# A change to a kernel

A Trainium2 kernel in raw Bass. Each change is traced through the code before it is run; then its result is given, and at the end why.

## The inputs

The reference program's inputs, by name, type and shape:

~~~text
L0_attn_x: float32 [16, 512, 128]
L0_attn_Wq: float32 [16, 64, 128]
L0_attn_bq: float32 [16, 64]
L0_attn_Wk: float32 [16, 64, 128]
L0_attn_bk: float32 [16, 64]
L0_attn_Wv: float32 [16, 64, 128]
L0_attn_bv: float32 [16, 64]
L0_attn_proj: float32 [1024, 128]
L0_ffn_W: float32 [128, 128]
L0_ffn_Wp: float32 [32, 128]
L0_ffn_bp: float32 [32]
L0_ffn_sim: float32 [32, 4]
L0_ffn_temp: float32 [1]
L0_ffn_Wd0: float32 [1, 128]
L0_ffn_Wu0: float32 [128, 1]
L0_ffn_Wd1: float32 [2, 128]
L0_ffn_Wu1: float32 [128, 2]
L0_ffn_Wd2: float32 [4, 128]
L0_ffn_Wu2: float32 [128, 4]
L0_ffn_Wd3: float32 [8, 128]
L0_ffn_Wu3: float32 [128, 8]
~~~

## The kernel

This version passes the check below. Parts that the changes do not touch are left out, as marked.

~~~python
from contextlib import ExitStack
import concourse.bass as bass
from concourse import mybir
F32 = mybir.dt.float32
F32R = mybir.dt.float32r
ALU = mybir.AluOpType
ACT = mybir.ActivationFunctionType
AX_X = mybir.AxisListType.X
P = 128
NBATCH, S, E = 16, 512, 128
H, DH = 16, 64
NPAIR = H // 2
NBLK = S // P
RANKS = (1, 2, 4, 8)
NEXP = len(RANKS)
RMAX = max(RANKS)
PROJ = 32
PARTS, PART = 3, NEXP * RMAX
GATED = PARTS * PART
NRD = PROJ + PART
LN_EPS = 1e-5
CLAMP_MAX = 4.605170185988092
L2_EPS = 1e-12
L2_EPS_SQ = 1e-24
INV_SCALE = 1.0 / DH ** 0.5
MASKED = -1e30
HUGE = 3e38
UNITS = NPAIR * NBLK
OCT = 8
NOCT = H // OCT
OCT_PAIRS = OCT // 2
OCT_STEPS = OCT_PAIRS * NBLK
ROWS = S // H
LAG_T = 3
LAG_PV = (9, 9)
LAG_Z = 10
LAG_OUT = ((27, 31, 35, 39), (25, 27, 31, 35))
NROT = 4
JOBS = {}
LEAD = {"k": NBLK, "q": NBLK + 1}
for _p in range(NPAIR):
    for _kind in LEAD:
        JOBS[(NBLK * _p - LEAD[_kind]) % UNITS] = (_kind, _p)
JOBS[5] = ("router", 0)
JOBS[25] = ("xt", 0)
JOBS[26] = ("gated", 0)
V_STEPS = (29, 30, 2, 6, 10, 14, 18, 21)
for _n, _s in enumerate(V_STEPS):
    JOBS[_s] = ("v", _n)
AHEAD = (25, 27, 28, 29, 30, 31)
MOVED_STEPS = sorted(_s for _s in JOBS if JOBS[_s][0] in LEAD)
KEY_AHEAD = max(_s for _s in JOBS if JOBS[_s][0] == "k")
COPIES = {"q": 4, "k": 4}
HI_KINDS = ("q", "k", "xt")
STEP_ROUTER, STEP_GATED = 5, 26
STEP_EVAC, STEP_BASE, STEP_OUT, STEP_FINAL, STEP_LORA = 20, 23, 22, 23, 29
STEPS_STATS, STEP_AGGR, STEP_VAR = (15, 19), 20, 21
STEP_XRES = 28
STEP_PRODUCTS, STEP_UNORM, STEP_EXPERTS = 8, 12, 17
R_CHAIN = 14
R_FIRST = 23
def bank_of(s):
    return s % 2
def count_jobs(s, kinds=None):
    jobs = [j for j in JOBS if bank_of(j) == bank_of(s) and (kinds is None or JOBS[j][0] in kinds)]
    return len([j for j in jobs if j in AHEAD]) + len([j for j in jobs if j <= s]), len(jobs)
class Counts:
    def __init__(self, eng, b):
        self.eng, self.b, self.base = eng, b, {}
    def at(self, per_batch, k):
        if isinstance(self.b, int):
            return self.b * per_batch + k
        if per_batch not in self.base:
            self.base[per_batch] = self.eng.snap(self.b * per_batch)
        return self.base[per_batch] + k if k else self.base[per_batch]
    def fixed(self, value):
        if not isinstance(value, int):
            self.eng.compute_val(value)
        return value
    def head(self, s, h):
        return self.at(2 * UNITS, 2 * s + h + 1)
    def unit(self, s):
        return self.at(UNITS, s + 1)
    def values(self, p, h):
        return self.at(H, 2 * p + h + 1)
    def pair(self, p):
        return self.at(NPAIR, p + 1)
    def moved(self, p):
        per_pair = 16 * (COPIES["q"] + COPIES["k"])
        return self.at(per_pair * NPAIR // 2, per_pair * (p // 2 + 1))
    def oct(self, o):
        return self.at(NOCT, o + 1)
    def job(self, s, back=0):
        n, per_batch = count_jobs(s)
        return self.at(per_batch, n - back * per_batch)
    def hi(self, s, back=0):
        n, per_batch = count_jobs(s, HI_KINDS)
        return self.at(per_batch, n - back * per_batch)
def due(s, lag, every, first, tail):
    n, rest = divmod(s - lag, every)
    return None if rest or (first and n < 0) or (tail and n >= 0) else n
def wait(eng, semaphore, value):
    if not isinstance(value, int) or value > 0:
        eng.wait_ge(semaphore, value)
def own(h):
    return slice(DH * h, DH * h + DH)
def other(h):
    return own(1 - h)
def width(s):
    return P * (s % NBLK + 1)
def build(nc, x, Wq, bq, Wk, bk, Wv, bv, proj, W, Wp, bp, sim, temp, Wd, Wu, out):
    with ExitStack() as ctx:
        def sb(name, shape, dt=F32):
            return ctx.enter_context(nc.sbuf_tensor(name, shape, dt))
        def psum(name):
            return ctx.enter_context(nc.psum_tensor(name, [P, S], F32))
        def sem(name):
            return ctx.enter_context(nc.semaphore(name))
# ... lines 119 to 122 left out
        jobp = [psum(f"jobp{n}") for n in range(2)]
# ... lines 124 to 158 left out
        xt = sb("xt", [P, S])
        xt_hi = sb("xt_hi", [P, S], F32R)
        xt_lo = sb("xt_lo", [P, S], F32R)
        xq_hi = sb("xq_hi", [P, S], F32R)
        xq_lo = sb("xq_lo", [P, S], F32R)
# ... lines 164 to 193 left out
        gated = sb("gated", [P, NBLK, PART])
# ... lines 195 to 226 left out
        ln_chain = sem("ln_chain")
        var_ready = sem("var_ready")
        rstd_ready = sem("rstd_ready")
        xn_ready = sem("xn_ready")
        s_ready = sem("s_ready")
        sm_ready = sem("sm_ready")
        p_ready = sem("p_ready")
        r_ready = sem("r_ready")
        pn_ready = sem("pn_ready")
        t_ready = sem("t_ready")
        pt_ready = [sem(f"pt_ready{h}") for h in range(2)]
        pv_ready = sem("pv_ready")
        z_hi_ready = sem("z_hi_ready")
        z_ready = sem("z_ready")
        o_ready = sem("o_ready")
        y_copied = sem("y_copied")
        y_ready = sem("y_ready")
        final_ready = sem("final_ready")
        job_ready = [sem(f"job_ready{n}") for n in range(2)]
        job_hi = [sem(f"job_hi{n}") for n in range(2)]
        job_done = [sem(f"job_done{n}") for n in range(2)]
        ln_centred = sem("ln_centred")
        products_ready = sem("products_ready")
        unorm_ready = sem("unorm_ready")
        unorm_clamped = sem("unorm_clamped")
        unorm_root = sem("unorm_root")
        lg_ready = sem("lg_ready")
        lg_exp = sem("lg_exp")
        gated_ready = sem("gated_ready")
        r_chain = sem("r_chain")
        def z_views(p):
            both = zp[:].rearrange("p (r c) -> p c r", c=NPAIR)
            o, n = p // OCT_PAIRS % 2, p % OCT_PAIRS
            high, low = (z[:, o, :, 2 * n:2 * n + 2, :].rearrange("p c h r -> p c (h r)") for z in (z_hi, z_lo))
            return high, both, low
        def evens_first(t):
            return t.rearrange("p (i q t) -> p i t q", q=P // 2, t=2)
        def by_parity(t):
            return t.rearrange("p (i t q) -> p i t q", q=P // 2, t=2)
        block = ctx.enter_context(nc.Block())
        n_small = 3 + 2 * NEXP
        @block.sync
        def _(sp):
            def tok(t):
                return t.rearrange("(n p) e -> p n e", p=P)
            sp.dma_start(xin[:], tok(x[0])).then_inc(xin_loaded, 16)
            def load_weights(n, w):
                sp.dma_start(w_in[n], w.rearrange("(c a) d e -> (a d) c e", a=2)).then_inc(w_loaded[n], 16)
# ... lines 275 to 295 left out
            def rows(t, b):
                if isinstance(b, int):
                    return tok(t[b])
                return t[bass.ds(b, 1), :, :].rearrange("o (n p) e -> p (o n) e", p=P)
            def move(c, s):
                kind, n = JOBS[s]
                bank, moved = bank_of(s), qk_moved[n % 2]
                sp.wait_ge(job_hi[bank], c.hi(s))
                for h in range(2):
                    if kind == "q":
# ... lines 306 to 311 left out
                if kind == "q":
                    sp.wait_ge(job_done[bank], c.job(s))
                    for h in range(2):
                        sp.dma_start(q_parts[other(h), h, n % 2, :].bitcast(F32),
                                     q_lo[own(h), n % 2, :].bitcast(F32)).then_inc(moved, 16)
            def batch(b):
                c = Counts(sp, b)
                first, last = b == 0 if isinstance(b, int) else False, b is last_batch
                if not last:
                    sp.wait_ge(xn_ready, c.at(1, 1))
                    sp.dma_start(xin[:], rows(x, b + 1)).then_inc(xin_loaded, 16)
                for s in MOVED_STEPS:
                    if s < STEP_FINAL:
                        move(c, s)
                if not first:
                    sp.wait_ge(final_ready, c.at(1, 0))
                    sp.dma_start(rows(out, b - 1), osb[:]).then_inc(out_stored, 16)
                for s in MOVED_STEPS:
                    if s >= STEP_FINAL and not (last and s in AHEAD):
                        move(c, s)
                    if s == STEP_XRES:
                        if not first:
                            sp.wait_ge(out_stored, c.at(16, 0))
                        sp.dma_start(xres[:], rows(x, b)).then_inc(xres_loaded, 16)
            last_batch = NBATCH - 1
            for s in MOVED_STEPS:
                if s in AHEAD:
                    move(Counts(sp, -1), s)
            batch(0)
            for b in range(1, last_batch):
# ... lines 342 to 347 left out
        def _(pool):
# ... lines 349 to 354 left out
            nc.gpsimd.memset(small_in[:, 1:3, :], 0.0).then_inc(zeroed, 1)
            nc.gpsimd.memset(bv_rows, 0.0).then_inc(zeroed, 1)
            nc.gpsimd.memset(k_low[:].bitcast(F32), 0.0).then_inc(zeroed, 1)
            nc.gpsimd.memset(token_heads, 1.0).then_inc(zeroed, 1)
            nc.gpsimd.memset(late_rows[:], -1.0).then_inc(zeroed, 1)
            for e in range(NEXP):
                nc.gpsimd.memset(ramp[:, :, e:e + 1], float(NEXP - e)).then_inc(zeroed, 1)
            pool.wait_ge(zeroed, 11 + NEXP)
            nc.gpsimd.affine_select(out=ident[:], in_=ident[:], compare_op=ALU.not_equal, fill=1.0,
                                    base=0, pattern=[[-1, P]], channel_multiplier=1).then_inc(consts_ready, 1)
            for odd in range(2):
                pool.wait_ge(consts_ready, 1 + odd)
                diagonal = mask[64 * odd:64 * odd + 64, S - P:S]
                nc.gpsimd.affine_select(out=diagonal, in_=diagonal, compare_op=ALU.is_ge, fill=MASKED,
                                        base=odd, pattern=[[-1, P]], channel_multiplier=2).then_inc(consts_ready, 1)
            def layernorm(c):
                pool.wait_ge(var_ready, c.at(1, 2))
                nc.gpsimd.tensor_tensor(rstd[:], var_eps[:], power[:, 0, :], ALU.pow).then_inc(rstd_ready, 1)
                nc.gpsimd.tensor_tensor(xn[:], xin[:], meanvar[:, :, 0:1].to_broadcast([P, NBLK, E]), ALU.subtract)\
                    .then_inc(ln_centred, 1)
                pool.wait_ge(ln_centred, c.at(1, 2))
                pool.wait_ge(rstd_ready, c.at(1, 2))
                nc.gpsimd.tensor_tensor(xn[:], xn[:], rstd[:].unsqueeze(2).to_broadcast([P, NBLK, E]), ALU.mult)\
                    .then_inc(xn_ready, 1)
            pool.wait_ge(consts_ready, 3)
            layernorm(Counts(pool, -1))
            def rows_from(tile, step, base):
                nc.gpsimd.affine_select(out=tile, in_=tile, compare_op=ALU.is_ge, fill=0.0, base=base,
                                        pattern=[[step, tile.shape[1]]], channel_multiplier=-ROWS * step)\
                    .then_inc(heads_marked, 1)
            rows_from(token_heads, 1, ROWS * GATED)
            pool.wait_ge(heads_marked, 1)
            rows_from(token_heads, -1, ROWS - 1 - ROWS * GATED)
            nc.gpsimd.affine_select(out=late_rows[:], in_=late_rows[:], compare_op=ALU.is_ge, fill=0.0,
                                    base=-(GATED + H), pattern=[[0, 1]], channel_multiplier=1).then_inc(heads_marked, 1)
            pool.wait_ge(heads_marked, 2)
            nc.gpsimd.tensor_tensor(gated_t[:], token_heads[:, 0:S], token_heads[:, S:2 * S], ALU.add)\
                .then_inc(heads_marked, 1)
            pool.wait_ge(heads_marked, 4)
            def pad_low_keys(c, s, setup=False):
                n = JOBS[s][1]
                made = c.fixed(c.job(s))
                scaled = 0 if setup else c.fixed(c.head(s, 1))
                pool.wait_ge(zeroed, 11 + NEXP)
                if not setup:
                    pool.wait_ge(pn_ready, scaled)
                pool.wait_ge(job_done[bank_of(s)], made)
                for h in range(2):
                    nc.gpsimd.tensor_copy(k_low[own(h), h, n % 2, :], k_lo[own(h), :].bitcast(F32))\
                        .then_inc(low_padded, 1)
                pool.wait_ge(low_padded, c.values(n + (NPAIR if s in AHEAD else 0), 1))
            pad_low_keys(Counts(pool, -1), KEY_AHEAD, setup=True)
            pool.wait_ge(proj_loaded, 16)
            nc.gpsimd.tensor_copy(proj_hi[:], projs).then_inc(proj_split, 1)
            pool.wait_ge(proj_split, 1)
            nc.gpsimd.tensor_tensor(proj_lo[:], projs, proj_hi[:].bitcast(F32), ALU.subtract).then_inc(proj_split, 1)
            pool.wait_ge(simsq_ready, 1)
            nc.gpsimd.tensor_tensor(sim_norm[:, 1, :], sim_norm[:, 0, :], power[:, 1, 0:NEXP], ALU.pow)\
                .then_inc(simnorm_ready, 1)
            def normalise(c, s):
                pool.wait_ge(r_ready, c.unit(s))
                for h in range(2):
                    part = prob[:, s % NROT, h, 0:width(s)]
                    scale = rden[:, s % NROT, h:h + 1].to_broadcast([P, width(s)])
                    nc.gpsimd.tensor_tensor(part, part, scale, ALU.mult).then_inc(pn_ready, 1)
            def batch(b, last):
                c = Counts(pool, b)
                for s in range(UNITS):
                    if s == STEP_UNORM:
                        squared = c.fixed(c.at(1, 1))
                        pool.wait_ge(consts_ready, 3)
                        pool.wait_ge(unorm_ready, squared)
                        nc.gpsimd.tensor_scalar(unorm[:, 1, :], unorm[:, 0, :], L2_EPS_SQ, None, ALU.max)\
                            .then_inc(unorm_clamped, 1)
                        pool.wait_ge(unorm_clamped, c.at(1, 1))
                        nc.gpsimd.tensor_tensor(unorm[:, 2, :], unorm[:, 1, :], power[:, 0, :], ALU.pow)\
                            .then_inc(unorm_root, 1)
                    if s == STEP_PRODUCTS:
                        pool.wait_ge(simn_ready, 1)
                        pool.wait_ge(job_done[bank_of(STEP_ROUTER)], c.job(STEP_ROUTER))
                        nc.gpsimd.tensor_tensor(usq[:], u[:], u[:], ALU.mult)
                        nc.gpsimd.tensor_tensor(uprod[:], u[:].unsqueeze(2).to_broadcast([P, NBLK, NEXP, PROJ]),
                                                simn[:].unsqueeze(1).to_broadcast([P, NBLK, NEXP, PROJ]), ALU.mult)\
                            .then_inc(products_ready, 1)
                    normalise(c, s)
                    if s in JOBS and JOBS[s][0] == "k" and not (last and s in AHEAD):
                        pad_low_keys(c, s)
                    if s == STEP_VAR and not last:
                        layernorm(c)
            batch(0, False)
            for b in range(1, NBATCH - 1):
                batch(b, False)
            batch(NBATCH - 1, True)
        @block.scalar
        def _(act):
            def weights(n):
                for bank in (2 * n, 2 * n + 1):
                    act.wait_ge(wbank_ready, bank + 1)
                    nc.scalar.activation(w_hi[n][:, S * (bank % 2):S * (bank % 2) + S], weight_banks[bank][:], ACT.Copy)\
                        .then_inc(w_hi_ready, 1)
            def job(c, s, back=0):
                kind, n = JOBS[s]
                bank = bank_of(s)
                if kind not in HI_KINDS and kind != "v":
                    return
                act.wait_ge(job_ready[bank], c.job(s, back))
                if kind == "v":
                    nc.scalar.activation(v_sb[:, n % NBLK, S * (n // NBLK):S * (n // NBLK) + S], jobp[bank][:], ACT.Copy,
                                         scale=INV_SCALE).then_inc(job_done[bank], 1)
                    return
                if kind == "xt":
                    nc.scalar.activation(xt_hi[:], jobp[bank][:], ACT.Copy)
                    nc.scalar.activation(by_parity(xq_hi[:]), evens_first(jobp[bank][:]), ACT.Copy)
                    nc.scalar.activation(xt[:], jobp[bank][:], ACT.Copy).then_inc(job_hi[bank], 1)
                elif kind == "k":
                    nc.scalar.activation(k_hi[:], jobp[bank][:], ACT.Identity,
                                         bias=bqk[:, NPAIR + n:NPAIR + n + 1]).then_inc(job_hi[bank], 1)
                else:
                    nc.scalar.activation(q_hi[:, n % 2, :], jobp[bank][:], ACT.Identity,
                                         bias=bqk[:, n:n + 1]).then_inc(job_hi[bank], 1)
            def evacuate_z(c, p):
                act.wait_ge(pv_ready, c.values(p, 1))
                if p % OCT_PAIRS == 0:
                    wait(act, o_ready, c.oct(p // OCT_PAIRS - 2))
                nc.scalar.activation(*z_views(p)[0:2], ACT.Copy).then_inc(z_hi_ready, 1)
            def evacuate_sum(c):
                act.wait_ge(o_ready, c.at(NOCT, 0))
                nc.scalar.activation(y_t[:], outp[:], ACT.Copy).then_inc(y_copied, 1)
            def exponentials(c, s):
                for h in range(2):
                    act.wait_ge(sm_ready, c.head(s, h))
                    part = prob[:, s % NROT, h, 0:width(s)]
                    nc.scalar.activation(part, part, ACT.Exp,
                                         bias=nmax[:, s % NROT, h:h + 1], scale=-1.0,
                                         accum_out=den[:, s % NROT, h:h + 1]).then_inc(p_ready, 1)
            def evacuate_pt(c, s):
                act.wait_ge(t_ready, c.head(s, 0))
                i, p = s % NBLK, s // NBLK
                if i == 0:
                    wait(act, pv_ready, c.values(p - 2, 0))
                src = ptp[0][:, 0:width(s)].rearrange("p (j q) -> p j q", q=P)
                nc.scalar.activation(pt[:, p % 2, 0, 0:i + 1, P * i:P * i + P], src, ACT.Copy)\
                    .then_inc(pt_ready[0], 1)
            weights(0)
            weights(1)
            act.wait_ge(bqk_ready, 1)
            for s in AHEAD:
                job(Counts(act, -1), s)
                if JOBS[s][0] == "xt":
                    weights(2)
                if JOBS[s][0] == "k":
                    act.wait_ge(temp_ready, 1)
                    nc.scalar.activation(gate_scale[:], temp_c[:], ACT.Exp).then_inc(gate_scale_ready, 1)
            def step(c, s, first=False, last=False, tail=False):
                p = due(s, LAG_Z, NBLK, first, tail)
                if p is not None:
                    evacuate_z(c, p)
                if not tail:
                    if s - 1 in JOBS and not (last and s - 1 in AHEAD):
                        job(c, s - 1)
                    if s == 0 and not first:
                        job(c, UNITS - 1, back=1)
                    if s == STEP_EXPERTS:
                        act.wait_ge(lg_ready, c.at(1, 1))
                        nc.scalar.activation(lg[:, 3, :, :], lg[:, 2, :, :], ACT.Exp).then_inc(lg_exp, 1)
                unit = due(s, LAG_T, 1, first, tail)
                if unit is not None:
                    evacuate_pt(c, unit)
                if not tail:
                    exponentials(c, s)
                if s == STEP_EVAC and not first:
                    evacuate_sum(c)
            def batch(b, first, last):
                c = Counts(act, b)
                for s in range(UNITS):
                    step(c, s, first, last)
            batch(0, True, False)
            for b in range(1, NBATCH - 1):
                batch(b, False, False)
            batch(NBATCH - 1, False, True)
            c = Counts(act, NBATCH)
            for s in range(STEP_EVAC + 1):
                step(c, s, tail=True)
        @block.vector
        def _(dve):
            def statistics(c, half):
                dve.wait_ge(xin_loaded, c.at(16, 32))
                for n in range(2 * half, 2 * half + 2):
                    last = nc.vector.bn_stats(stats[:, n, :], xin[:, n, :])
                if half == 1:
                    last.then_inc(ln_chain, 1)
            def aggregates(c):
                dve.wait_ge(ln_chain, c.at(2, 3))
                nc.vector.memset(eps[:], LN_EPS)
                for n in range(NBLK):
                    last = nc.vector.bn_aggr(meanvar[:, n, :], stats[:, n, :])
                last.then_inc(ln_chain, 1)
            def variances(c):
                dve.wait_ge(ln_chain, c.at(2, 4))
                nc.vector.tensor_tensor(var_eps[:], meanvar[:, :, 1], eps[:], ALU.add).then_inc(var_ready, 1)
            def job(c, s, back=0):
                kind, n = JOBS[s]
                bank = bank_of(s)
                src = jobp[bank]
                if kind == "v":
                    return
                if kind in HI_KINDS:
                    dve.wait_ge(job_hi[bank], c.hi(s, back))
                else:
                    dve.wait_ge(job_ready[bank], c.job(s, back))
                if kind == "k":
                    done = nc.vector.scalar_tensor_tensor(
                        out=k_lo[:], in0=src[:], scalar=bqk[:, NPAIR + n:NPAIR + n + 1],
                        in1=k_hi[:].bitcast(F32), op0=ALU.add, op1=ALU.subtract)
                elif kind == "q":
                    done = nc.vector.scalar_tensor_tensor(
                        out=q_lo[:, n % 2, :], in0=src[:], scalar=bqk[:, n:n + 1],
                        in1=q_hi[:, n % 2, :].bitcast(F32), op0=ALU.add, op1=ALU.subtract)
                elif kind == "xt":
                    nc.vector.tensor_tensor(xt_lo[:], src[:], xt_hi[:].bitcast(F32), ALU.subtract)
                    done = nc.vector.tensor_tensor(by_parity(xq_lo[:]), evens_first(src[:]),
                                                   by_parity(xq_hi[:].bitcast(F32)), ALU.subtract)
                elif kind == "router":
                    rd = src[:, 0:NBLK * NRD].rearrange("p (n r) -> p n r", r=NRD)
                    nc.vector.tensor_tensor(u[:], rd[:, :, 0:PROJ],
                                            bp_b[:].unsqueeze(1).to_broadcast([P, NBLK, PROJ]), ALU.add)
                    done = nc.vector.tensor_copy(dn[:], rd[:, :, PROJ:NRD])
                else:
                    done = nc.vector.tensor_copy(gated_t[0:GATED, :], src[0:GATED, :])
                done.then_inc(job_done[bank], 1)
            before = Counts(dve, -1)
            for half in range(2):
                statistics(before, half)
            aggregates(before)
            variances(before)
            links = [0]
            def link(ins):
                links[0] += 1
                ins.then_inc(setup_chain, 1)
                dve.wait_ge(setup_chain, links[0])
            def weights(n):
                for bank in (2 * n, 2 * n + 1):
                    dve.wait_ge(w_hi_ready, bank + 1)
                    cols = slice(S * (bank % 2), S * (bank % 2) + S)
                    nc.vector.tensor_tensor(w_lo[n][:, cols], weight_banks[bank][:], w_hi[n][:, cols].bitcast(F32),
                                            ALU.subtract).then_inc(w_lo_ready, 1)
            weights(0)
            dve.wait_ge(bqk_bank_ready, 1)
            nc.vector.tensor_copy(bqk[:], jobp[0][:, 0:2 * NPAIR]).then_inc(bqk_ready, 1)
            weights(1)
            for s in AHEAD:
                job(before, s)
                if JOBS[s][0] == "xt":
                    weights(2)
                    dve.wait_ge(sim_loaded, 32)
# ... lines 610 to 613 left out
            link(nc.vector.tensor_copy(up_parts[:, 1, :], up))
            nc.vector.tensor_tensor(up_parts[:, 2, :], up, up_parts[:, 0, :].bitcast(F32), ALU.subtract)\
                .then_inc(up_ready, 1)
            link(nc.vector.tensor_tensor(sim_sq[:], sim_b[:], sim_b[:], ALU.mult))
            nc.vector.tensor_reduce(sim_norm[:, 0, :], sim_sq[:].rearrange("p a b -> p b a"), AX_X, ALU.add)\
                .then_inc(simsq_ready, 1)
            def rest():
                dve.wait_ge(proj_split, 2)
                dve.wait_ge(small_bank_ready, 1)
                link(nc.vector.tensor_copy(wt_hi[:], zp[:, 0:P]))
                nc.vector.tensor_tensor(wt_lo[:], zp[:, 0:P], wt_hi[:].bitcast(F32), ALU.subtract).then_inc(small_ready, 1)
                nc.vector.tensor_copy(wrd[:], zp[:, P:P + NRD]).then_inc(small_ready, 1)
                nc.vector.tensor_copy(wut[0:GATED, :], zp[0:GATED, 2 * P:3 * P]).then_inc(small_ready, 1)
# ... lines 627 to 634 left out
            def value_bias():
                dve.wait_ge(bias_bank_ready, 1)
                dve.wait_ge(heads_marked, 4)
                link(nc.vector.tensor_copy(bias_hi[GATED:P, :], outp[GATED:P, 0:E]))
                link(nc.vector.scalar_tensor_tensor(
                    out=wut[GATED:P, :], in0=bias_hi[GATED:P, :].bitcast(F32), scalar=late_rows[GATED:P, 0:1],
                    in1=outp[GATED:P, 0:E], op0=ALU.mult, op1=ALU.add))
            def reciprocals(c, s):
                dve.wait_ge(p_ready, c.head(s, 1))
                nc.vector.reciprocal(rden[:, s % NROT, :], den[:, s % NROT, :]).then_inc(r_ready, 1)
            def maximum(c, s):
                cols = width(s)
                for h in range(2):
                    scored, turned = c.fixed(c.head(s, h)), c.fixed(c.head(s - NROT, h))
                    dve.wait_ge(consts_ready, 3)
                    dve.wait_ge(s_ready, scored)
                    wait(dve, t_ready, turned)
                    nc.vector.tensor_tensor_reduce(
                        out=prob[:, s % NROT, h, 0:cols], in0=scores[h][:, 0:cols], in1=mask[:, S - cols:S],
                        scale=-INV_SCALE, scalar=HUGE, op0=ALU.add, op1=ALU.min,
                        accum_out=nmax[:, s % NROT, h:h + 1]).then_inc(sm_ready, 1)
            def evacuate_pt(c, s):
                dve.wait_ge(t_ready, c.head(s, 1))
                i, p = s % NBLK, s // NBLK
                if i == 0:
                    wait(dve, pv_ready, c.values(p - 2, 1))
                src = ptp[1][:, 0:width(s)].rearrange("p (j q) -> p j q", q=P)
                nc.vector.tensor_copy(pt[:, p % 2, 1, 0:i + 1, P * i:P * i + P], src).then_inc(pt_ready[1], 1)
            def low_z(c, p):
                dve.wait_ge(z_hi_ready, c.pair(p))
                high, both, low = z_views(p)
                nc.vector.tensor_tensor(low, both, high.bitcast(F32), ALU.subtract).then_inc(z_ready, 1)
            def final(c):
                dve.wait_ge(y_ready, c.at(1, 0))
                dve.wait_ge(xres_loaded, c.at(16, 0))
                nc.vector.tensor_tensor(osb[:].rearrange("p n e -> p (n e)"), jobp[bank_of(STEP_OUT)][:],
                                        xres[:].rearrange("p n e -> p (n e)"), ALU.add).then_inc(final_ready, 1)
            def router(c, t):
                def prior(n):
                    dve.wait_ge(r_chain, c.at(R_CHAIN, n))
                def over_experts(m):
                    return m.unsqueeze(2).to_broadcast([P, NBLK, NEXP])
                t -= R_FIRST
                logits, shifted, exps, weights, chosen, ranked, first, routed = (lg[:, n, :, :] for n in range(1, 9))
                if t == 0:
                    dve.wait_ge(products_ready, c.at(1, 1))
                    nc.vector.tensor_reduce(unorm[:, 0, :], usq[:], AX_X, ALU.add).then_inc(unorm_ready, 1)
                    nc.vector.tensor_reduce(lg[:, 0, :, :], uprod[:], AX_X, ALU.add).then_inc(r_chain, 1)
                if t == 4:
                    dve.wait_ge(unorm_root, c.at(1, 1))
                    prior(1)
                    nc.vector.tensor_tensor(logits, lg[:, 0, :, :], over_experts(unorm[:, 2, :]), ALU.mult)\
                        .then_inc(r_chain, 1)
                if t == 5:
                    prior(2)
                    nc.vector.tensor_reduce(row[:, 0, :], logits, AX_X, ALU.max).then_inc(r_chain, 1)
                if t == 6:
                    prior(3)
                    nc.vector.tensor_tensor(shifted, logits, over_experts(row[:, 0, :]), ALU.subtract)\
                        .then_inc(lg_ready, 1)
                if t == 13:
                    dve.wait_ge(lg_exp, c.at(1, 1))
                    nc.vector.tensor_reduce(row[:, 1, :], exps, AX_X, ALU.add).then_inc(r_chain, 1)
                if t == 14:
                    prior(4)
                    nc.vector.reciprocal(row[:, 2, :], row[:, 1, :]).then_inc(r_chain, 1)
                if t == 15:
                    prior(5)
                    nc.vector.tensor_tensor(weights, exps, over_experts(row[:, 2, :]), ALU.mult).then_inc(r_chain, 1)
                if t == 16:
                    prior(6)
                    nc.vector.tensor_reduce(row[:, 3, :], weights, AX_X, ALU.max).then_inc(r_chain, 1)
# ... lines 707 to 723 left out
                if t == 22:
                    prior(12)
                    nc.vector.tensor_tensor(gated[:].rearrange("p n (e r) -> p n e r", r=RMAX),
                                            dn[:].rearrange("p n (e r) -> p n e r", r=RMAX),
                                            routed.unsqueeze(3).to_broadcast([P, NBLK, NEXP, RMAX]), ALU.mult)\
                        .then_inc(r_chain, 1)
                if t == 23:
                    prior(13)
                    nc.vector.tensor_copy(gated_parts[:, :, 0:PARTS:2, :],
                                          gated[:].unsqueeze(2).to_broadcast([P, NBLK, 2, PART])).then_inc(r_chain, 1)
                if t == 24:
                    prior(14)
                    nc.vector.tensor_tensor(gated_parts[:, :, 1, :], gated[:],
                                            gated_parts[:, :, 0, :].bitcast(F32), ALU.subtract)\
                        .then_inc(gated_ready, 1)
            def step(c, s, first=False, last=False, tail=False):
                if not tail:
                    maximum(c, s)
                    router(c, 2 * s)
# ... lines 743 to 765 left out
                router(c, 2 * s + 1)
            def batch(b, first, last):
                c = Counts(dve, b)
                for s in range(UNITS):
                    step(c, s, first, last)
                    if first and s == 1:
                        rest()
                    if first and s == 3:
                        value_bias()
# ... lines 775 to 782 left out
        def _(pe):
            def job(c, s):
                kind, n = JOBS[s]
                bank = bank_of(s)
                dst = jobp[bank]
                if s == STEP_OUT + 2:
                    wait(pe, final_ready, c.at(1, 0))
                wait(pe, job_done[bank], c.job(s) - 1)
                if kind in ("q", "k"):
                    w = 0 if kind == "q" else 1
                    cols = slice(P * n, P * n + P)
                    high, low = (xq_hi, xq_lo) if kind == "q" else (xt_hi, xt_lo)
                    for a, m in ((w_hi, high), (w_hi, low), (w_lo, high)):
                        done = nc.tensor.matmul(dst[:], a[w][:, cols], m[:], start=a is w_hi and m is high,
                                                stop=a is w_lo)
                elif kind == "v":
                    cols, keys = slice(S * (n // NBLK), S * (n // NBLK) + S), slice(P * (n % NBLK), P * (n % NBLK) + P)
                    for a, m in ((xt_hi, w_hi), (xt_hi, w_lo), (xt_lo, w_hi)):
                        done = nc.tensor.matmul(dst[:], a[:, keys], m[2][:, cols], start=a is xt_hi and m is w_hi,
                                                stop=a is xt_lo)
                elif kind == "xt":
                    pe.wait_ge(xn_ready, c.at(1, 2))
                    for i in range(NBLK):
                        done = nc.tensor.transpose(dst[:, P * i:P * i + P], xn[:, i, :], ident[:])
                elif kind == "router":
                    pe.wait_ge(small_ready, 3)
                    for i in range(NBLK):
                        done = nc.tensor.matmul(dst[:, NRD * i:NRD * i + NRD], xt[:, P * i:P * i + P], wrd[:],
                                                start=True, stop=True)
                else:
                    pe.wait_ge(gated_ready, c.at(1, 1))
                    for i in range(NBLK):
                        done = nc.tensor.transpose(dst[0:PARTS * PART, P * i:P * i + P],
                                                   gated_parts[:, i, :, :].rearrange("p a b -> p (a b)").bitcast(F32),
                                                   ident[:])
                done.then_inc(job_ready[bank], 1)
            def weights(n):
                pe.wait_ge(w_loaded[n], 16)
                for bank in (2 * n, 2 * n + 1):
                    for j in range(4):
                        last = nc.tensor.transpose(weight_banks[bank][:, P * j:P * j + P],
                                                   w_in[n][:, 4 * (bank % 2) + j, :], ident[:])
                    last.then_inc(wbank_ready, 1)
            pe.wait_ge(consts_ready, 1)
            weights(0)
# ... lines 828 to 843 left out
            def rest():
                pe.wait_ge(small_loaded, 16 * n_small)
                nc.tensor.transpose(zp[:, 0:P], small_in[:, 0, :], ident[:])
                nc.tensor.transpose(zp[:, P:P + NRD], small_in[0:NRD, 1, :], ident[0:NRD, 0:NRD])
                pe.wait_ge(bv_loaded, 64)
                nc.tensor.transpose(zp[:, 3 * P:4 * P], bv_rows, ident[:])
                pe.wait_ge(up_ready, 1)
                nc.tensor.transpose(zp[0:PARTS * PART, 2 * P:3 * P],
                                    up_parts[:].rearrange("p a b -> p (a b)").bitcast(F32), ident[:])\
                    .then_inc(small_bank_ready, 1)
            def value_bias():
                pe.wait_ge(small_ready, 4)
                pe.wait_ge(proj_loaded, 16)
                for n in range(NPAIR):
                    done = nc.tensor.matmul(outp[:, 0:E], bvt[:], projs[:, n, :], start=n == 0, stop=n == NPAIR - 1)
                done.then_inc(bias_bank_ready, 1)
            def score(c, s):
                i, p = s % NBLK, s // NBLK
                if i == 0:
                    pe.wait_ge(qk_moved[p % 2], c.moved(p))
                    pe.wait_ge(low_padded, c.values(p, 1))
                queries = slice(P * i, P * i + P)
                for h in range(2):
                    wait(pe, sm_ready, c.head(s - 1, h))
                    nc.tensor.matmul(scores[h][:, 0:width(s)], q_parts[:, h, p % 2, queries],
                                     k_twice[:, h, p % 2, 0:width(s)], start=True, stop=False)
                    nc.tensor.matmul(scores[h][:, 0:width(s)], q_parts[:, h, p % 2, queries],
                                     k_low[:, h, p % 2, 0:width(s)], start=False, stop=True).then_inc(s_ready, 1)
            def transpose(c, s):
                for h in range(2):
                    pe.wait_ge(pn_ready, c.head(s, h))
                    wait(pe, pt_ready[h], c.unit(s - 1))
                    for j in range(s % NBLK + 1):
                        done = nc.tensor.transpose(ptp[h][:, P * j:P * j + P], prob[:, s % NROT, h, P * j:P * j + P],
                                                   ident[:])
                    done.then_inc(t_ready, 1)
            def values(c, p, h):
                pe.wait_ge(pt_ready[h], c.unit(NBLK * p + NBLK - 1))
                if h == 0:
                    wait(pe, z_ready, c.pair(p - 1))
                if h == 0 and p in (0, NPAIR // 2):
                    for bank in range(2):
                        made = [js for js in V_STEPS[:4] if js not in AHEAD] if p == 0 else V_STEPS[4:]
                        made = [js for js in made if bank_of(js) == bank]
                        if made:
                            pe.wait_ge(job_done[bank], c.job(max(made)))
                col = DH * (2 * (p % NPAIR) + h)
                z0 = S // 2 * h
                for j in reversed(range(NBLK)):
                    for odd in range(2):
                        seen = pt[:, p % 2, h, j, :].rearrange("p (i t q) -> p i t q", t=2, q=P // 2)[:, j:, odd, :]
                        done = nc.tensor.matmul(zp[DH * odd:DH * odd + DH, z0 + P // 2 * j:z0 + S // 2],
                                                v_sb[:, j, col:col + DH], seen, start=j == NBLK - 1, stop=j == 0,
                                                skip_group_check=True)
                done.then_inc(pv_ready, 1)
            def project(c, o, quarter):
                pe.wait_ge(z_ready, c.pair(OCT_PAIRS * (o + 1) - 1))
                pe.wait_ge(proj_split, 2)
                cols = OCT * ROWS * (o % NOCT)
                for n in range(NPAIR // 4 * quarter, NPAIR // 4 * (quarter + 1)):
                    for a, m in ((proj_hi, z_hi), (proj_hi, z_lo), (proj_lo, z_hi)):
                        done = nc.tensor.matmul(outp[:, cols:cols + OCT * ROWS], a[:, n, :], m[:, o % 2, n, :, :],
                                                start=False, stop=False, skip_group_check=True)
                if quarter == 3:
                    done.then_inc(o_ready, 1)
            def base(c):
                wait(pe, y_copied, c.at(1, 0))
                for a, m in ((wt_hi, xt_hi), (wt_hi, xt_lo), (wt_lo, xt_hi)):
                    nc.tensor.matmul(outp[:], a[:], m[:], start=a is wt_hi and m is xt_hi, stop=False,
                                     skip_group_check=True)
            def lora(c):
                pe.wait_ge(job_done[bank_of(STEP_GATED)], c.job(STEP_GATED))
                nc.tensor.matmul(outp[:], wut[:], gated_t[:], start=False, stop=False, skip_group_check=True)
            def transpose_sum(c, tail):
                bank = bank_of(STEP_OUT)
                if not tail:
                    pe.wait_ge(job_done[bank], c.job(STEP_OUT))
                pe.wait_ge(y_copied, c.at(1, 0))
                for i in range(NBLK):
                    cols = slice(P * i, P * i + P)
                    done = nc.tensor.transpose(jobp[bank][:, cols], y_t[:, cols], ident[:])
                done.then_inc(y_ready, 1)
            def step(c, s, first=False, last=False, tail=False):
                if not tail:
                    score(c, s)
                unit = due(s, LAG_T, 1, first, tail)
                if unit is not None:
                    transpose(c, unit)
                for h in range(2):
                    p = due(s, LAG_PV[h], NBLK, first, tail)
                    if p is not None:
                        values(c, p, h)
                for o in range(NOCT):
                    for quarter in range(4):
                        n = due(s, OCT_STEPS * o + LAG_OUT[o][quarter], UNITS, first, tail)
                        if n is not None:
                            project(c, NOCT * n + o, quarter)
                if s == STEP_OUT and not first:
                    transpose_sum(c, tail)
                if tail:
                    return
                if s == STEP_BASE:
                    base(c)
                if s == STEP_LORA:
                    lora(c)
                if s in JOBS and not (last and s in AHEAD):
                    job(c, s)
            def batch(b, first, last):
                c = Counts(pe, b)
                for s in range(UNITS):
                    step(c, s, first, last)
                    if first and s == 0:
                        rest()
                    if first and s == 2:
                        value_bias()
            batch(0, True, False)
            for b in range(1, NBATCH - 1):
                batch(b, False, False)
            batch(NBATCH - 1, False, True)
            c = Counts(pe, NBATCH)
            for s in range(STEP_OUT + 1):
                step(c, s, tail=True)
_INS = ["x", "Wq", "bq", "Wk", "bk", "Wv", "bv", "proj"]
_FFN = ["W", "Wp", "bp", "sim", "temp"]
_NAMES = ([f"L0_attn_{n}" for n in _INS] + [f"L0_ffn_{n}" for n in _FFN]
          + [f"L0_ffn_Wd{n}" for n in range(NEXP)] + [f"L0_ffn_Wu{n}" for n in range(NEXP)])
def kernel(**inputs):
# ... lines 971 to 976 left out
    for name in _NAMES:
        a = _np.ascontiguousarray(inputs[name])
        arrays[f"in_{name}_dram"] = a
        args.append(nc.dram_tensor(f"in_{name}_dram", a.shape, _mybir.dt.from_np(a.dtype), kind="ExternalInput").ap())
    out = nc.dram_tensor("out_0_dram", (NBATCH, S, E), F32, kind="ExternalOutput").ap()
# ... lines 982 to 985 left out
~~~

## The check

Each version is built for the chip and then run in the instruction-level simulator with its race detector on. The run must end, and the outputs must be finite and agree with the reference within bounds. A version can fail by a data race, a semaphore race, a deadlock, NaN or inf, wrong values, a read of memory that it has not written, or a refusal by the build. The simulator fills memory that was never written with NaN and refuses most reads of bytes that still belong to an earlier tile.

## Change 1, to the kernel above

~~~diff
--- before.py
+++ after.py
@@ -41,10 +41,10 @@
 for _p in range(NPAIR):
     for _kind in LEAD:
         JOBS[(NBLK * _p - LEAD[_kind]) % UNITS] = (_kind, _p)
-JOBS[5] = ("router", 0)
+JOBS[1] = ("router", 0)
 JOBS[25] = ("xt", 0)
-JOBS[26] = ("gated", 0)
-V_STEPS = (29, 30, 2, 6, 10, 14, 18, 21)
+JOBS[17] = ("gated", 0)
+V_STEPS = (29, 30, 2, 6, 10, 14, 18, 22)
 for _n, _s in enumerate(V_STEPS):
     JOBS[_s] = ("v", _n)
 AHEAD = (25, 27, 28, 29, 30, 31)
@@ -52,13 +52,14 @@
 KEY_AHEAD = max(_s for _s in JOBS if JOBS[_s][0] == "k")
 COPIES = {"q": 4, "k": 4}
 HI_KINDS = ("q", "k", "xt")
-STEP_ROUTER, STEP_GATED = 5, 26
-STEP_EVAC, STEP_BASE, STEP_OUT, STEP_FINAL, STEP_LORA = 20, 23, 22, 23, 29
-STEPS_STATS, STEP_AGGR, STEP_VAR = (15, 19), 20, 21
+STEP_ROUTER, STEP_GATED = 1, 17
+STEP_EVAC, STEP_BASE, STEP_OUT, STEP_FINAL, STEP_LORA = 20, 24, 21, 21, 24
+STEPS_STATS, STEP_AGGR, STEP_VAR = (5, 9), 13, 17
+STEP_RSTD, STEP_CENTRE, STEP_SCALE = 18, 19, 21
 STEP_XRES = 28
-STEP_PRODUCTS, STEP_UNORM, STEP_EXPERTS = 8, 12, 17
+STEP_PRODUCTS, STEP_UNORM, STEP_EXPERTS = 3, 5, 9
 R_CHAIN = 14
-R_FIRST = 23
+R_FIRST = 8
 def bank_of(s):
     return s % 2
 def count_jobs(s, kinds=None):
@@ -243,6 +244,7 @@
         y_ready = sem("y_ready")
         final_ready = sem("final_ready")
         job_ready = [sem(f"job_ready{n}") for n in range(2)]
+        xq_hi_ready = sem("xq_hi_ready")
         job_hi = [sem(f"job_hi{n}") for n in range(2)]
         job_done = [sem(f"job_done{n}") for n in range(2)]
         ln_centred = sem("ln_centred")
@@ -367,17 +369,23 @@
                 diagonal = mask[64 * odd:64 * odd + 64, S - P:S]
                 nc.gpsimd.affine_select(out=diagonal, in_=diagonal, compare_op=ALU.is_ge, fill=MASKED,
                                         base=odd, pattern=[[-1, P]], channel_multiplier=2).then_inc(consts_ready, 1)
-            def layernorm(c):
+            def root(c):
                 pool.wait_ge(var_ready, c.at(1, 2))
                 nc.gpsimd.tensor_tensor(rstd[:], var_eps[:], power[:, 0, :], ALU.pow).then_inc(rstd_ready, 1)
+            def centre(c):
+                pool.wait_ge(var_ready, c.at(1, 2))
                 nc.gpsimd.tensor_tensor(xn[:], xin[:], meanvar[:, :, 0:1].to_broadcast([P, NBLK, E]), ALU.subtract)\
                     .then_inc(ln_centred, 1)
+            def scale_rows(c):
                 pool.wait_ge(ln_centred, c.at(1, 2))
                 pool.wait_ge(rstd_ready, c.at(1, 2))
                 nc.gpsimd.tensor_tensor(xn[:], xn[:], rstd[:].unsqueeze(2).to_broadcast([P, NBLK, E]), ALU.mult)\
                     .then_inc(xn_ready, 1)
             pool.wait_ge(consts_ready, 3)
-            layernorm(Counts(pool, -1))
+            before = Counts(pool, -1)
+            root(before)
+            centre(before)
+            scale_rows(before)
             def rows_from(tile, step, base):
                 nc.gpsimd.affine_select(out=tile, in_=tile, compare_op=ALU.is_ge, fill=0.0, base=base,
                                         pattern=[[step, tile.shape[1]]], channel_multiplier=-ROWS * step)\
@@ -439,8 +447,12 @@
                     normalise(c, s)
                     if s in JOBS and JOBS[s][0] == "k" and not (last and s in AHEAD):
                         pad_low_keys(c, s)
-                    if s == STEP_VAR and not last:
-                        layernorm(c)
+                    if s == STEP_RSTD and not last:
+                        root(c)
+                    if s == STEP_CENTRE and not last:
+                        centre(c)
+                    if s == STEP_SCALE and not last:
+                        scale_rows(c)
             batch(0, False)
             for b in range(1, NBATCH - 1):
                 batch(b, False)
@@ -463,8 +475,8 @@
                                          scale=INV_SCALE).then_inc(job_done[bank], 1)
                     return
                 if kind == "xt":
+                    nc.scalar.activation(by_parity(xq_hi[:]), evens_first(jobp[bank][:]), ACT.Copy).then_inc(xq_hi_ready, 1)
                     nc.scalar.activation(xt_hi[:], jobp[bank][:], ACT.Copy)
-                    nc.scalar.activation(by_parity(xq_hi[:]), evens_first(jobp[bank][:]), ACT.Copy)
                     nc.scalar.activation(xt[:], jobp[bank][:], ACT.Copy).then_inc(job_hi[bank], 1)
                 elif kind == "k":
                     nc.scalar.activation(k_hi[:], jobp[bank][:], ACT.Identity,
@@ -520,10 +532,10 @@
                 unit = due(s, LAG_T, 1, first, tail)
                 if unit is not None:
                     evacuate_pt(c, unit)
+                if s == STEP_EVAC and not first:
+                    evacuate_sum(c)
                 if not tail:
                     exponentials(c, s)
-                if s == STEP_EVAC and not first:
-                    evacuate_sum(c)
             def batch(b, first, last):
                 c = Counts(act, b)
                 for s in range(UNITS):
@@ -558,6 +570,10 @@
                 src = jobp[bank]
                 if kind == "v":
                     return
+                if kind == "xt":
+                    dve.wait_ge(xq_hi_ready, c.at(1, 2))
+                    nc.vector.tensor_tensor(by_parity(xq_lo[:]), evens_first(src[:]),
+                                            by_parity(xq_hi[:].bitcast(F32)), ALU.subtract)
                 if kind in HI_KINDS:
                     dve.wait_ge(job_hi[bank], c.hi(s, back))
                 else:
@@ -571,9 +587,7 @@
                         out=q_lo[:, n % 2, :], in0=src[:], scalar=bqk[:, n:n + 1],
                         in1=q_hi[:, n % 2, :].bitcast(F32), op0=ALU.add, op1=ALU.subtract)
                 elif kind == "xt":
-                    nc.vector.tensor_tensor(xt_lo[:], src[:], xt_hi[:].bitcast(F32), ALU.subtract)
-                    done = nc.vector.tensor_tensor(by_parity(xq_lo[:]), evens_first(src[:]),
-                                                   by_parity(xq_hi[:].bitcast(F32)), ALU.subtract)
+                    done = nc.vector.tensor_tensor(xt_lo[:], src[:], xt_hi[:].bitcast(F32), ALU.subtract)
                 elif kind == "router":
                     rd = src[:, 0:NBLK * NRD].rearrange("p (n r) -> p n r", r=NRD)
                     nc.vector.tensor_tensor(u[:], rd[:, :, 0:PROJ],
@@ -680,15 +694,15 @@
                     dve.wait_ge(products_ready, c.at(1, 1))
                     nc.vector.tensor_reduce(unorm[:, 0, :], usq[:], AX_X, ALU.add).then_inc(unorm_ready, 1)
                     nc.vector.tensor_reduce(lg[:, 0, :, :], uprod[:], AX_X, ALU.add).then_inc(r_chain, 1)
-                if t == 4:
+                if t == 6:
                     dve.wait_ge(unorm_root, c.at(1, 1))
                     prior(1)
                     nc.vector.tensor_tensor(logits, lg[:, 0, :, :], over_experts(unorm[:, 2, :]), ALU.mult)\
                         .then_inc(r_chain, 1)
-                if t == 5:
+                if t == 7:
                     prior(2)
                     nc.vector.tensor_reduce(row[:, 0, :], logits, AX_X, ALU.max).then_inc(r_chain, 1)
-                if t == 6:
+                if t == 8:
                     prior(3)
                     nc.vector.tensor_tensor(shifted, logits, over_experts(row[:, 0, :]), ALU.subtract)\
                         .then_inc(lg_ready, 1)
@@ -929,6 +943,10 @@
                 unit = due(s, LAG_T, 1, first, tail)
                 if unit is not None:
                     transpose(c, unit)
+                if not tail and s in JOBS and not (last and s in AHEAD):
+                    job(c, s)
+                if s == STEP_OUT and not first:
+                    transpose_sum(c, tail)
                 for h in range(2):
                     p = due(s, LAG_PV[h], NBLK, first, tail)
                     if p is not None:
@@ -938,16 +956,12 @@
                         n = due(s, OCT_STEPS * o + LAG_OUT[o][quarter], UNITS, first, tail)
                         if n is not None:
                             project(c, NOCT * n + o, quarter)
-                if s == STEP_OUT and not first:
-                    transpose_sum(c, tail)
                 if tail:
                     return
                 if s == STEP_BASE:
                     base(c)
                 if s == STEP_LORA:
                     lora(c)
-                if s in JOBS and not (last and s in AHEAD):
-                    job(c, s)
             def batch(b, first, last):
                 c = Counts(pe, b)
                 for s in range(UNITS):
~~~

### Trace

1. The hunks, in order.
- `JOBS`: router 5→1, gated 26→17, last v 21→22; this touches the `jobp` bank of each.
- Step constants: OUT/FINAL 21, BASE/LORA 24, stats (5, 9), AGGR 13, VAR 17, root/centre/scale 18/19/21, products 3, UNORM 5, EXPERTS 9, `R_FIRST` 8.
- New semaphore `xq_hi_ready`.
- Pool: `layernorm` split into three parts (`rstd`, `xn`), called in setup and in the batches.
- ACT xt job: the `xq_hi` copy goes first and increments the new semaphore.
- ACT step: `evacuate_sum` goes before `exponentials`.
- DVE xt job: `xq_lo` is computed after `xq_hi_ready` and before `job_hi`; `xt_lo` follows.
- DVE router: times 4/5/6 become 6/7/8.
- PE step: `job` and `transpose_sum` move ahead of `values` and `project`.

2. Job table. The k jobs sit at 28,0,4,...,24 and q at 27,31,3,...,23. Steps 1, 17 and 22 are free of both. Bank 1 has 1,3,7,11,15,17,19,23,25,27,29,31, which is 12. Bank 0 has 0,2,...,24,28,30, which is 15. For step 25, `count_jobs` gives 4+9=13, so `Counts(-1)` gives 1 and batch b gives 12b+13. For step 1 it gives 5. Each PE job waits `c.job(s) - 1`, so the mixed ACT and DVE increments of `job_done` stay ordered.

3. Does the router at step 1 deadlock in batch 0? PE step 0 is followed by `rest()`, and PE step 1 then waits `small_ready` 3. DVE increments it in `rest()` after its step 1. That step needs `score(1)`, issued before the router. The DVE job dispatch is partly left out; its `back` parameter matches ACT's lag of one step, and with that lag DVE reaches router job 1 in step 2, after `rest()`. The printed lines show no cycle. `xt` is ordered by the `job_done[1]` wait of 4, which follows `job_hi` and so ACT's last xt copy.

4. Router chain. Pool step 3 waits for 5 on `job_done[1]`, then writes `usq` and `uprod`. DVE t=0 is argument 8, step 4. Pool step 5 waits `unorm_ready`. DVE t=6 is argument 14, step 7, and waits `unorm_root`. t=8 is step 8 and feeds ACT step 9; t=13 is argument 21, step 10, and waits `lg_exp`. t=22,23 fall in step 15 and t=24 in step 16. PE step 17 waits `gated_ready`. Every producer is earlier than its consumer. The middle of the chain is left out, but its `prior` numbering is untouched.

5. Is `dn` or `u` overwritten too soon? `dn` is read in DVE step 15 by the t=22 multiply, whose `r_chain` increment DVE waits for with `prior(13)` at t=23, and is rewritten by the next router job. Pool's read of `u` completes before `products_ready`, which DVE waits on at t=0. Both close.

6. Layernorm. The new x arrives after SP waits `xn_ready` b+1. Statistics wait `xin_loaded` 16b+32; aggregates wait `ln_chain` 2b+3 and variances 2b+4. Pool root and centre both wait `var_ready` b+2, and scale waits `ln_centred` and `rstd_ready`. Centre at step 19 overwrites `xn`, whose last reader was PE's earlier xt job; Pool's step 3 wait on `job_done[1]` follows that job. The xt job at 25 waits `xn_ready` b+2, made at step 21. The chain is ordered.

7. Output path. The last project for the earlier batch has 51-32=19. ACT step 20 waits `o_ready` 2b before copying `y_t`. PE step 21 waits `job_done[1]` for 4+7=11 (q job 19) and `y_copied` b, then transposes into `jobp[1]`. DVE's final increments `final_ready`; job 23 is the next bank 1 job, and `if s == STEP_OUT + 2` makes it wait. SP moves 0 to 20 before waiting for final, so it still supplies pair 6 for step 24. In the tail PE runs 0..21 and ACT 0..20. SP's `xres` load at 28 follows its `final_ready` wait.

8. Base and lora at 24 use the old `xt_hi` before xt job 25 replaces it. The first project of this batch is at 27, so `start=True` on the base erases no projection. Lora waits `job_done[1]` for 4+6=10, after DVE filled `gated_t`. DVE's `value_bias` rows were written far earlier in its queue.

9. PE reorder and `v_sb`. Values for p=0..3 run at 9,13,17,21; the first-half overwrites begin at 29. Values for p=4..7 run at 25,29,1,5; the second-half overwrites begin at 10. At p=4, `made` is 10,14,18,22, all bank 0, and waits for job 22. Moving jobs in front of values at steps 1, 17, 25 and 29 adds waits only on earlier DVE, ACT or Pool work. No cycle results.

10. `xq_hi_ready` count. Setup raises it to 1 and `Counts(-1).at(1, 2)` is 1. Batch b raises it to b+2 and waits for b+2. Only the ACT xt job increments it. There is no semaphore ambiguity.

11. What runs beside DVE's new early subtract? ACT issues, in order:
`activation(by_parity(xq_hi[:]), evens_first(jobp[bank][:]), ...).then_inc(xq_hi_ready, 1)`
`activation(xt_hi[:], jobp[bank][:], ACT.Copy)`
`activation(xt[:], jobp[bank][:], ACT.Copy).then_inc(job_hi[bank], 1)`
DVE does `dve.wait_ge(xq_hi_ready, c.at(1, 2))`, then `tensor_tensor(by_parity(xq_lo[:]), evens_first(src[:]), ...)` with `src = jobp[bank]`. The job is 25, so both use `jobp[1]`, a [128, 512] fp32 tensor: one whole bank in all four quadrants.

12. Does any wait separate those reads? After the first ACT copy, ACT waits on nothing before its next two. DVE's `job_hi` wait now comes after the `xq_lo` subtract. The old order had `dve.wait_ge(job_hi[bank], c.hi(s, back))` before both DVE reads, covering all three ACT reads. Each ACT copy streams 512 elements per partition and the DVE subtract does the same, so ACT's `xt_hi` read and DVE's read start on the same event and overlap. The Trainium skill's PSUM page states that ScalarE and VectorE in one bank and quadrant together raise `PSUM_COLLISION`, read against read included, with wrong data for the readers.

13. Does the destination side rescue it? `xq_lo`, `xt_hi` and `xt` are different SBUF tensors, so there is no byte race there. The bank conflict remains and is met first in setup, at AHEAD's step 25, before any batch. Other printed shared-bank pairs are kept apart: `weight_banks` by `w_hi_ready`, `zp` by `z_hi_ready`, q and k jobs by `job_hi`, and `ptp` by separate tensors per head.

14. Weighing. The schedule moves, counts and buffer reuses close on printed lines, with the omitted DVE step lines as a residual doubt. The one open fault is the unordered ACT and DVE access to `jobp[1]` in the xt job, present on every pass through it. It changes no value by byte ordering, so it counts only if the detector treats two reads of one PSUM bank as a conflict. The check names a bank conflict among data races, so the forecast is a data race at the setup xt job.

Verdict before the run: it fails with a data race (chance of passing: 32 in 100).

### Result

The version failed with a data race.

~~~text
PsumBankConflict: PSUM bank conflict (core 0): DVE READ(jobp1) and the earlier Activation READ(jobp1) both use PSUM bank 7, partitions 0-31, and nothing orders them: the earlier instruction is Activation instruction #7 and engine DVE is only synchronized with Activation instructions through #5.
Prior Instruction I-4195 : ACT Activation out=[dt.float32@xt_set:[[512, 128], [1, 512]]] in=[dt.float32@jobp1_set:[[512, 128], [1, 512]], 0, 1, 0] func=ActivationFunctionType.Copy  update:S[job_hi1]++1
Current Instruction I-8605 : DVE TensorTensor wait:S[xq_hi_ready]>=1 out=[dt.float32r@xq_lo_set:[[512, 128], [1, 512]]] in=[dt.float32@jobp1_set:[[512, 128], [128, 4], [1, 2], [2, 64]], dt.float32@xq_hi_set:[[512, 128], [1, 512]]] op=AluOpType.subtract 
Prior Instruction Traceback:
  File
~~~

## Trying a fix

Steps 11 and 12 found this: Activation #7 is the `xt` copy, which increments `job_hi1`; the DVE subtract waits only for `xq_hi_ready` >= 1, which orders it through #5. Both read `jobp1`, bank 7. The early subtract must read SBUF instead.

~~~diff
--- before.py
+++ after.py
@@ -476,7 +476,7 @@
                     return
                 if kind == "xt":
-                    nc.scalar.activation(by_parity(xq_hi[:]), evens_first(jobp[bank][:]), ACT.Copy).then_inc(xq_hi_ready, 1)
-                    nc.scalar.activation(xt_hi[:], jobp[bank][:], ACT.Copy)
-                    nc.scalar.activation(xt[:], jobp[bank][:], ACT.Copy).then_inc(job_hi[bank], 1)
+                    nc.scalar.activation(by_parity(xq_hi[:]), evens_first(jobp[bank][:]), ACT.Copy)
+                    nc.scalar.activation(xt[:], jobp[bank][:], ACT.Copy).then_inc(xq_hi_ready, 1)
+                    nc.scalar.activation(xt_hi[:], jobp[bank][:], ACT.Copy).then_inc(job_hi[bank], 1)
                 elif kind == "k":
                     nc.scalar.activation(k_hi[:], jobp[bank][:], ACT.Identity,
@@ -573,5 +573,5 @@
                 if kind == "xt":
                     dve.wait_ge(xq_hi_ready, c.at(1, 2))
-                    nc.vector.tensor_tensor(by_parity(xq_lo[:]), evens_first(src[:]),
+                    nc.vector.tensor_tensor(by_parity(xq_lo[:]), evens_first(xt[:]),
                                             by_parity(xq_hi[:].bitcast(F32)), ALU.subtract)
                 if kind in HI_KINDS:
~~~

The early subtract now reads `xt` and `xq_hi`, both in SBUF and complete at `xq_hi_ready`, while ACT alone reads `jobp[1]` for `xt_hi`. DVE reads that bank only after `job_hi`. `xt` is an fp32 copy, so values and counts stay. The next write of `xt` follows `job_done` through PE and `job_ready`. No space is added. The main risk is a later fault hidden by this setup stop, perhaps around the left-out DVE step lines. Chance of passing: 79 in 100.

The patched version passed the check.

The pass confirms that the early subtract on SBUF operands clears the conflict; the patched version was not run on a chip. It cures the fault and keeps the schedule. It gives up some overlap: `xq_lo` now starts after two ACT copies and can overlap only the `xt_hi` copy. "The early subtract must read SBUF instead" is too strong: moving the subtract behind the `job_hi` wait would also order the reads.

## Why change 1 failed

The rule is from the Trainium skill's PSUM page: two engines in one bank and quadrant must be ordered, reads included, and on trn2 colliding ScalarE and VectorE reads mostly returned wrong data. Before the change, the `job_hi` wait stood in front of both DVE reads, behind all three ACT copies. A chip would be harmed where the streams overlap. This kernel on a chip: not run.

The trace in hindsight. The forecast was right, by the right cause. Steps 11 and 12 decided it. Step 12 describes the overlap with the `xt_hi` copy; the message names the later `xt` copy, in the same unordered run.

Two statements of the trace are false, and neither carries the fault found in steps 11 and 12. Step 14 says that the check names a bank conflict among data races; the check as printed names a data race and does not mention bank conflicts. Step 8 says that base and lora use the old `xt_hi`; only `base` reads it, while `lora` reads `wut` and `gated_t`.

Step 3 rests partly on the left-out DVE dispatch, taken from ACT's lag of one step, and step 4 on the left-out middle of the router chain. The result settles step 14's doubt: the detector does count two reads of one bank. The patched version keeps the moved schedule and passes, which supports the conclusions of steps 2 to 10 that the schedule is ordered.

To carry over. When one engine's access to a PSUM bank is moved ahead of a wait, list every access by the other engines to the same bank and quadrants that the remaining waits do not order against it. Here those are the ACT reads issued after the increment that DVE now waits on. Read against read still needs an order, unless the moved instruction takes its operand from an SBUF copy whose completion it waits for.
